# A change to a kernel

A Trainium2 kernel in raw Bass. Each change is traced through the code before it is run; then its result is given, and at the end why.

## The inputs

From the reference program:

~~~python
kernel_name = 'mk_vit_tower_cls_d2_tok_img1024_r4_108501'
~~~

The reference program's inputs, by name, type and shape:

~~~text
x: float32 [8, 1, 512, 256]
cls_tok: float32 [1, 1, 256]
L0_tok_w_qkv: float32 [768, 256]
L0_tok_b_qkv: float32 [768]
L0_tok_w_out: float32 [256, 256]
L0_tok_b_out: float32 [256]
L0_attn_W_alpha_w: float32 [256, 256]
L0_attn_W_alpha_b: float32 [256]
L0_attn_W_B_w: float32 [256, 256]
L0_attn_W_B_b: float32 [256]
L0_attn_W_C_w: float32 [256, 256]
L0_attn_W_C_b: float32 [256]
L0_attn_D_param: float32 [256]
L0_attn_ln_w: float32 [256]
L0_attn_ln_b: float32 [256]
L0_ffn_w1: float32 [1024, 256]
L0_ffn_conv_w: float32 [1024, 1, 3]
L0_ffn_conv_b: float32 [1024]
L0_ffn_w2: float32 [256, 1024]
L1_attn_W_in: float32 [1024, 256]
L1_attn_conv_w: float32 [512, 1, 4]
L1_attn_conv_b: float32 [512]
L1_attn_A_log: float32 [512, 16]
L1_attn_W_dt: float32 [512, 64]
L1_attn_b_dt: float32 [512]
L1_attn_W_B: float32 [16, 256]
L1_attn_W_C: float32 [16, 256]
L1_attn_W_out: float32 [256, 512]
L1_ffn_w_gate: float32 [1024, 256]
L1_ffn_w_up: float32 [1024, 256]
L1_ffn_w_down: float32 [256, 1024]
~~~

## The kernel

This version passes the check below. Parts that the changes do not touch are left out, as marked.

~~~python
from contextlib import ExitStack
import numpy as np
import concourse.bass as bass
from concourse import mybir
F32 = mybir.dt.float32
BF16 = mybir.dt.bfloat16
ALU = mybir.AluOpType
ACT = mybir.ActivationFunctionType
AX_X = mybir.AxisListType.X
RADD = bass.bass_isa.ReduceOp.add
B, S, D = 8, 512, 256
T = S + 1
P = 128
KT = D // P
H, HD = 16, 16
HG = 4
NG = H // HG
QT = S // P
HID = 1024
HT = HID // P
DI, NS, DTR = 512, 16, 64
DT = DI // P
PAIR = 2
TURNS = B // PAIR
EPS = 1e-5
QMAX = 127.0
ROUND = 1.5 * 2.0 ** 23
SPLIT = T // 2 + 1
CHUNKS = ((0, P), (P, P), (SPLIT, P), (SPLIT + P, P), (2 * P, 1))
BANK = 512
ROWS_MAX = 6 * HD
KROWS = ROWS_MAX + 3
Q_PARTS = (0, 0, 1, 0, 1, 2)
K_PARTS = (0, 1, 0, 2, 1, 0)
VEC = {}
# ... lines 36 to 41 left out
NVEC = _n
SETUP_POOL = 6
SETUP_DVE = 6 + 5 + 2 + 15 + 1
DVE_TILES = 5
POOL_F = (1, 2, 4, 5, 7)
POOL_G = (0, 2, 3, 5, 6)
def tile_count(shared, p, c):
    mine = [k for k in range(HT) if (k in shared) == (c in shared)]
    return p * len(mine) + mine.index(c) + 1
Q_STEPS = (3, 3, 4, 5)
GU_ORDER = ["G0", "G1"] + [n for c in range(HT - 2) for n in (f"G{c + 2}", f"U{c}")] + [f"U{HT - 2}", f"U{HT - 1}"]
def plan_fills():
    order = []
    def each(*names):
        for p in range(PAIR):
            order.extend((n, p) for n in names)
    def ln(q):
        each(f"mean{q}")
        each(f"var{q}")
    def quantiser(q):
        each(f"T{q}")
        each(f"I{q}", f"S{q}")
# ... lines 64 to 85 left out
FILLS = {}
for _i, _f in enumerate(plan_fills()):
    FILLS[_f] = (_i % 4, _i // 4)
NFILL = [sum(1 for s, _ in FILLS.values() if s == k) for k in range(4)]
NGRP = PAIR * NG
HEADS = PAIR * H
LAG_ST, LAG_PV = 6, 10
M_TILE = 1
STEPS = HEADS + LAG_PV
O_STEP = LAG_PV + H + 3
def plan_units():
    u = []
    for s in range(STEPS):
        for t in range(QT):
            if s < HEADS:
                u.append(("S", s, t))
            if t == M_TILE and s % HG == 0 and 0 < s <= HEADS:
                u.append(("M", s // HG - 1))
        if s in (O_STEP, O_STEP + 1):
            u.append(("O", 0, s - O_STEP))
    u += [("O", 1, 0), ("O", 1, 1)]
    return u
UNITS = {k: i for i, k in enumerate(plan_units())}
def build(nc, x, w, scratch, out):
    with ExitStack() as ctx:
        def sb(name, shape, dt=F32):
            return ctx.enter_context(nc.sbuf_tensor(name, shape, dt))
        signals = []
        def signal(name):
            signals.append(ctx.enter_context(nc.semaphore(name)))
            return signals[-1]
# ... lines 117 to 125 left out
        wout = sb("wout", [P, DT, D])
# ... lines 127 to 134 left out
        ident = sb("ident", [P, P])
# ... lines 136 to 146 left out
        big = sb("big", [P, 2 * (2 * HT * T + 16)])
# ... lines 148 to 159 left out
        def big8(p, n):
            o = p * 2 * W8 + n * W8
            return big[:, o:o + W8].rearrange("p (c t) -> p c t", c=HT)
        def big_un(p):
            o = p * 2 * W8
            return big[:, o:o + KT * T].rearrange("p (c t) -> p c t", c=KT)
        def big_sq(p):
            o = p * 2 * W8 + KT * T
            return big[:, o:o + KT * T].rearrange("p (c t) -> p c t", c=KT)
        def big4(p, n):
            o = p * 2 * W8 + 2 * KT * T + n * DT * T
            return big[:, o:o + DT * T].rearrange("p (c t) -> p c t", c=DT)
        def mid2(p, n):
            o = p * 4 * DT * T + n * KT * T
            return mid[:, o:o + KT * T].rearrange("p (c t) -> p c t", c=KT)
        def mid1(p, n):
            o = p * 4 * DT * T + n * T
            return mid[:, o:o + T]
        def mid4(p, n):
            o = p * 4 * DT * T + n * DT * T
            return mid[:, o:o + DT * T].rearrange("p (c t) -> p c t", c=DT)
        def mid_bf(p, n, c):
            o = p * 4 * DT * T + n * KT * T
            return mid[:, o:o + c * T // 2 + c % 2].bitcast(BF16)[:, 0:c * T].rearrange("p (c t) -> p c t", c=c)
        W4 = DT * S
        def st(n, i):
            o = (0, 3)[n] * W4 + i % (3, 2)[n] * W4
            return big[:, o:o + W4].rearrange("p (c t) -> p c t", c=DT)
        def c_row(i):
            o = 5 * W4 + (i % 2) * S
            return big[:, o:o + S]
        psum = ctx.enter_context(nc.psum_tensor("psum", [P, 8 * BANK], F32))
        def slot(name, p, rows=P):
            s, _ = FILLS[name, p]
            o = s * 2 * BANK + BANK - SPLIT
            return psum[0:rows, o:o + T]
        def flat_slot(name, p):
            s, _ = FILLS[name, p]
            return psum[:, s * 2 * BANK:s * 2 * BANK + BANK]
        def chunk(name, p, c):
            s, _ = FILLS[name, p]
            bank = psum[:, s * 2 * BANK:s * 2 * BANK + len(CHUNKS) * P].rearrange("p (c m) -> p c m", m=P)
            return bank[:, c]
        def unit(key):
            b = UNITS[key] % 3
            return psum[:, b * BANK:(b + 1) * BANK]
        def st_unit(v):
            o = (3 + 2 * (v % 2)) * BANK
            return psum[:, o:o + 2 * BANK].rearrange("p (k q) -> p k q", k=2)
        pv_bank = psum[:, 7 * BANK:8 * BANK]
        y_psum = psum[:, 0:4 * BANK].rearrange("p (c t) -> p c t", c=DT)
        c_psum = psum[:, 6 * BANK:7 * BANK]
        b_psum = psum[:, 7 * BANK:8 * BANK]
        def a_psum(j):
            o = (4 + j % 2) * BANK
            return psum[:, o:o + BANK]
        turn_start = ctx.enter_context(nc.semaphore("turn_start"))
        pe_done, act_done, dve_done, pool_done = (
            ctx.enter_context(nc.semaphore(f"{n}_done")) for n in ("pe", "act", "dve", "pool"))
        weights_in = ctx.enter_context(nc.semaphore("weights_in"))
        raw_in = ctx.enter_context(nc.semaphore("raw_in"))
        setup_pool = ctx.enter_context(nc.semaphore("setup_pool"))
        setup_dve = ctx.enter_context(nc.semaphore("setup_dve"))
        setup_act = ctx.enter_context(nc.semaphore("setup_act"))
        stored = ctx.enter_context(nc.semaphore("stored"))
        x_in = [ctx.enter_context(nc.semaphore(f"x_in{p}")) for p in range(PAIR)]
# ... lines 226 to 282 left out
        dt_ready = signal("dt_ready")
        dtx_ready = signal("dtx_ready")
        b_spread = signal("b_spread")
        c_spread = signal("c_spread")
        bc_first = signal("bc_first")
        first_full = signal("first_full")
        first_copied = signal("first_copied")
        first_state = signal("first_state")
        decay = signal("decay")
        c_copied = signal("c_copied")
        b_used = signal("b_used")
        scanned = signal("scanned")
        hc_ready = signal("hc_ready")
        y_summed = signal("y_summed")
        gated = signal("gated")
        h3_ready = signal("h3_ready")
        g_copied = signal("g_copied")
        g_pool = signal("g_pool")
        g_dve = signal("g_dve")
        g_silu = signal("g_silu")
        prod = signal("prod")
# ... lines 304 to 308 left out
        def col(name, k=0):
            return vec[:, VEC[name] + k:VEC[name] + k + 1]
        def q_of(q, p):
            return q * PAIR + p + 1
        def ln_of(q, p):
            return q_of(max(q - 1, 0), p)
        numbers = [sig.num for sig in signals]
        signal_range = range(min(numbers), max(numbers) + 1)
        def q_step(q, p, n):
            return PAIR * sum(Q_STEPS[:q]) + p * Q_STEPS[q] + n
        def q_inverse(q, p):
            return q_step(q, p, 4 if q == 3 else 2)
# ... lines 321 to 349 left out
        def wait_full(eng, name, p):
            s, n = FILLS[name, p]
            eng.wait_ge(full[s], n + 1)
# ... lines 353 to 355 left out
            def load_x(turn):
                for p in range(PAIR):
                    sp.dma_start(xin[:, p], x[turn * PAIR + p].rearrange("k p q -> p k q")).then_inc(x_in[p], 16)
# ... lines 359 to 371 left out
                def store_parts(p):
                    sp.wait_ge(qk_high, 4 * p + 4)
                    sp.wait_ge(qk_rest, 12 * p + 12)
                    sp.dma_start(scratch[p].rearrange("c t p q -> p c t q"), parts[p]).then_inc(parts_stored[p], 16)
                def stack_half(t):
                    for n, part in enumerate(Q_PARTS):
                        sp.dma_start(q_stack[HD * n:HD * n + HD, 8 * t:8 * t + 8, :],
                                     scratch[0, part, t].rearrange("(h d) q -> d h q", d=HD)).then_inc(stacked[0][t], 16)
                def stack_quarter(j):
                    r0 = j % 2 * HG * HD
                    for dst, slots, t0 in ((q_stack, Q_PARTS, 0), (k_stack, K_PARTS, 2)):
                        for n, part in enumerate(slots):
                            sp.dma_start(
                                dst[HD * n:HD * n + HD, HG * j:HG * j + HG, :],
                                scratch[1, part, t0 + j // 2, r0:r0 + HG * HD].rearrange(
                                    "(h d) q -> d h q", d=HD)).then_inc(stacked[1][j], 16)
                def stack_max(g):
                    sp.wait_ge(unit_free, UNITS["M", g] + 1)
                    h0 = HG * (g % NG)
                    for c in range(3):
                        sp.dma_start(q_stack[ROWS_MAX + c:ROWS_MAX + c + 1, h0:h0 + HG, :],
                                                   nm_rows[:, c, :]).then_inc(nm_stacked, 16)
# ... lines 394 to 422 left out
        def _(pe):
# ... lines 424 to 426 left out
            with pe.Fori(0, TURNS) as i:
                pe.wait_ge(turn_start, i + 1)
                pe.nop(nofuse=True)
                def slot_free(name, p):
                    s, n = FILLS[name, p]
                    if n:
                        sig, k = readers[in_slot[s, n - 1]]
                        pe.wait_ge(sig, k)
                def fill(name, p, products, rows=P):
                    slot_free(name, p)
                    o = slot(name, p, rows)
                    for a, b in ((0, SPLIT), (SPLIT, T)):
                        for n, (lhs, rhs) in enumerate(products):
                            mm = nc.tensor.matmul(o[:, a:b], lhs, rhs[:, a:b], start=(n == 0),
                                                  stop=(n == len(products) - 1))
                    mm.then_inc(full[FILLS[name, p][0]], 1)
                def layer_norm(q, stream):
                    for p in range(PAIR):
                        if q == 2:
                            pe.wait_ge(h1_ready, 2 * p + 2)
                        elif q == 3:
                            pe.wait_ge(h_ready, 2 * p + 2)
                        elif q == 4:
                            pe.wait_ge(h3_ready, 2 * p + 2)
                        else:
                            pe.wait_ge(cls_ready, p + 1)
                            pe.wait_ge(unit_free, UNITS["O", p, 1] + 1)
                        fill(f"mean{q}", p, [(mean_w[:, :], stream(p)[:, k]) for k in range(KT)])
                    for p in range(PAIR):
                        pe.wait_ge(ln_squared, ln_of(q, p))
                        sq = big_sq(p) if q == 3 else mid2(p, 2)
                        fill(f"var{q}", p, [(mean_w[:, :], sq[:, k]) for k in range(KT)])
                def token_maxima(q):
                    for p in range(PAIR):
                        pe.wait_ge(absmax_part, q_of(q, p))
                        slot_free(f"T{q}", p)
                        for c, (t0, n) in enumerate(CHUNKS):
                            mm = nc.tensor.transpose(chunk(f"T{q}", p, c)[0:n, :], mid1(p, 6)[:, t0:t0 + n], ident[:, :])
                        mm.then_inc(full[FILLS[f"T{q}", p][0]], 1)
                def token_rows(q):
                    for p in range(PAIR):
                        for name, which, step in (("I", 2, q_inverse(q, p)), ("S", 3, q_step(q, p, Q_STEPS[q]))):
                            pe.wait_ge(q_scale, step)
                            slot_free(f"{name}{q}", p)
                            o = slot(f"{name}{q}", p)
                            for c, (t0, n) in enumerate(CHUNKS):
                                mm = nc.tensor.matmul(o[:, t0:t0 + n], tok[0:n, p, which, c:c + 1].broadcast_to([n, P]),
                                                      ident[0:n, 0:n], start=True, stop=True)
                            mm.then_inc(full[FILLS[f"{name}{q}", p][0]], 1)
# ... lines 476 to 495 left out
                def unit_ready(key):
                    if UNITS[key] >= 3:
                        pe.wait_ge(unit_free, UNITS[key] - 2)
                def scores(h, t):
                    if t == 0 and h < H and h % 8 == 0:
                        pe.wait_ge(stacked[0][h // 8], 12 * 16)
                    if t == 0 and h >= H and h % HG == 0:
                        pe.wait_ge(stacked[1][h % H // HG], 12 * 16)
                    unit_ready(("S", h, t))
                    nc.tensor.matmul(unit(("S", h, t)), q_stack[0:ROWS_MAX, h % H, t * P:(t + 1) * P],
                                                  k_stack[0:ROWS_MAX, h % H, :], start=True, stop=True).then_inc(
                                                      unit_full, 1)
                def shifted(h, t):
                    v = 2 * h + t // 2
                    if h % HG == 0 and t == 0:
                        pe.wait_ge(nm_stacked, 48 * (h // HG + 1))
                    if t % 2 == 0 and v >= 2:
                        pe.wait_ge(probs_ready, v - 1)
                    mm = nc.tensor.matmul(st_unit(v)[:, t % 2], k_stack[0:KROWS, h % H, t * P:(t + 1) * P],
                                          q_stack[0:KROWS, h % H, :], start=True, stop=True)
                    if t % 2:
                        mm.then_inc(st_full, 1)
                def values(g, t):
                    if t == 0:
                        pe.wait_ge(probs_ready, 2 * HG * (g + 1))
                        if g:
                            pe.wait_ge(o_copied, g)
                    for j in range(HG):
                        mm = nc.tensor.matmul(pv_bank[32 * j:32 * j + 32, :], vaug[:, g // NG, t, HG * (g % NG) + j],
                                              probs[:, g % 2, j, t], start=(t == 0), stop=(t == QT - 1))
                    if t == QT - 1:
                        mm.then_inc(pv_done, 1)
                def project(p, c):
                    pe.wait_ge(o_normed, NG * (p + 1))
                    unit_ready(("O", p, c))
                    for g in range(NG):
                        mm = nc.tensor.matmul(unit(("O", p, c)), wo[:, g, c * P:(c + 1) * P], onorm[:, g],
                                              start=(g == 0), stop=(g == NG - 1))
                    mm.then_inc(unit_full, 1)
                for s in range(STEPS):
                    for t in range(QT):
# ... lines 537 to 542 left out
                        if t == M_TILE and s % HG == 0 and 0 < s <= HEADS:
# ... lines 544 to 546 left out
                            nc.tensor.transpose(unit(("M", g))[0:HG * QT, 0:P], negmax[:, g % 2],
                                                ident[:, :]).then_inc(unit_full, 1)
                    if s in (O_STEP, O_STEP + 1):
                        project(0, s - O_STEP)
# ... lines 551 to 588 left out
                for p in range(PAIR):
                    for c in range(DT):
                        fill(f"z{c}", p, [(wz[:, k, c * P:(c + 1) * P], big_un(p)[:, k]) for k in range(KT)])
                pe.wait_ge(z_silu, DT * PAIR)
                pe.wait_ge(bc_split, 6 * PAIR)
                pe.wait_ge(bc_first, 1)
                nc.tensor.matmul(c_psum[:, 0:PAIR * 32], ones96[:, :], bc0[:, :, :].rearrange("p b r -> p (b r)"),
                                 start=True, stop=True).then_inc(first_full, 1)
                def spread_row(k, r, o):
                    return nc.tensor.matmul(o, sel[:, r:r + 1].broadcast_to([96, P]), bcp[:, k // NS, 1:T],
                                            start=True, stop=True)
                def spread_b(k):
                    if k:
                        pe.wait_ge(b_used, k)
                    spread_row(k, k % NS, b_psum).then_inc(b_spread, 1)
                def spread_c(k):
                    if k:
                        pe.wait_ge(c_copied, k)
                    else:
                        pe.wait_ge(first_copied, 1)
                    spread_row(k, NS + k % NS, c_psum).then_inc(c_spread, 1)
                def add_y(k):
                    n = k % NS
                    pe.wait_ge(hc_ready, k + 1)
                    if n == 0 and k:
                        pe.wait_ge(gated, k // NS)
                    for c in range(DT):
                        mm = nc.tensor.matmul(y_psum[:, c], ident[:, :], st(1, k)[:, c], start=(n == 0),
                                              stop=(n == NS - 1))
                    mm.then_inc(y_summed, 1)
                spread_b(0)
                spread_c(0)
                spread_b(1)
                for k in range(PAIR * NS):
                    if k + 2 < PAIR * NS:
                        spread_b(k + 2)
                    if k + 1 < PAIR * NS:
                        spread_c(k + 1)
                    if k:
                        add_y(k - 1)
                add_y(PAIR * NS - 1)
                pe.wait_ge(gated, PAIR)
                pe.wait_ge(c_copied, NS * PAIR)
                pe.wait_ge(b_used, NS * PAIR)
                pe.wait_ge(scanned, DT * NS * PAIR)
                for p in range(PAIR):
                    for c in range(KT):
                        fill(f"w{c}", p, [(wout[:, k, c * P:(c + 1) * P], mid4(p, 0)[:, k]) for k in range(DT)])
                layer_norm(4, lambda p: hres[:, p])
                token_maxima(2)
                token_rows(2)
                for p in range(PAIR):
                    pe.wait_ge(q_ready, q_of(2, p))
                    for name in GU_ORDER:
                        wt, c = (wg if name[0] == "G" else wu), int(name[1])
                        fill(name, p, [(wt[:, k, c * P:(c + 1) * P], mid_bf(p, 1, 2)[:, k]) for k in range(KT)])
                token_maxima(3)
                token_rows(3)
# ... lines 647 to 654 left out
        def _(act):
            def run(o, a, func, **kw):
                return nc.scalar.activation(o, a, func, **kw)
            def load_ln_exp():
                nc.scalar.preload_act_table_set("natural_log_exp_and_others")
# ... lines 660 to 663 left out
            with act.Fori(0, TURNS) as i:
                act.wait_ge(turn_start, i + 1)
                act.nop(nofuse=True)
                def copy_rows(q):
                    for p in range(PAIR):
                        for n, name in enumerate(("I", "S")):
                            wait_full(act, f"{name}{q}", p)
                            run(mid1(p, 8 + n), slot(f"{name}{q}", p), ACT.Copy).then_inc(rows_copied, 1)
                def layer_norm(q):
                    for p in range(PAIR):
                        act.wait_ge(ln_centered, ln_of(q, p))
                        xc = big_un(p) if q == 3 else mid2(p, 0)
                        sq = big_sq(p) if q == 3 else mid2(p, 2)
                        run(sq, xc, ACT.Square).then_inc(ln_squared, 1)
                    if q == 0:
                        rstd(0, "var0", 14, scale=1.0 + EPS, bias=eps_sq[:, 0:1])
                        rstd(1, "var0", 15, bias=eps[:, 0:1])
                    else:
                        rstd(q, f"var{q}", 14, bias=eps[:, 0:1])
                def rstd(n, name, row, **kw):
                    for p in range(PAIR):
                        wait_full(act, name, p)
                        run(mid1(p, row), slot(name, p), ACT.Ln, **kw).then_inc(ln_rstd, 1)
                    for p in range(PAIR):
                        act.wait_ge(ln_rstd, 2 * PAIR * n + p + 1)
                        run(mid1(p, row), mid1(p, row), ACT.Exp, scale=-0.5).then_inc(ln_rstd, 1)
                load_ln_exp()
                for p in range(PAIR):
                    for c, name in enumerate(("q0", "q1", "k0", "k1")):
                        wait_full(act, name, p)
                        run(parts[p][:, 0, c], flat_slot(name, p), ACT.Identity,
                            bias=col("bq" if c < 2 else "bk", c % 2)).then_inc(qk_high, 1)
                act.wait_ge(parts_stored[0], 16)
                for t in range(2):
# ... lines 698 to 702 left out
                for s in range(LAG_ST, STEPS + 2):
                    h = s - LAG_ST
                    r, k = divmod(s - LAG_PV - HG + 1, HG)
                    for u in range(2):
# ... lines 707 to 715 left out
                        if r >= 0 and k == 0 and u == 1:
                            act.wait_ge(pv_done, r + 1)
                            if r:
                                act.wait_ge(o_normed, r)
                            run(osb[:, :], pv_bank, ACT.Copy).then_inc(o_copied, 1)
                    if r >= 0 and k == 1:
                        act.wait_ge(l_shuffled, r + 1)
# ... lines 723 to 747 left out
                for s in range(PAIR * HT + 5):
                    p, c = divmod(s, HT)
                    if s < PAIR * HT and c in POOL_F:
                        wait_full(act, f"f{c}", p)
                        run(big8(p, 0)[:, c], slot(f"f{c}", p), ACT.Copy).then_inc(f_copied, 1)
                    p, c = divmod(s - 2, HT)
                    if 0 <= p < PAIR:
                        act.wait_ge(f_pool if c in POOL_F else f_dve, tile_count(POOL_F, p, c))
                        run(big8(p, 1)[:, c], big8(p, 0)[:, c], ACT.Identity, bias=col("cb", c),
                                     scale=col("cw", 3 * c + 1)).then_inc(f_mid, 1)
# ... lines 758 to 764 left out
                for p in range(PAIR):
                    for c in range(DT):
                        wait_full(act, f"d{c}", p)
                        run(mid4(p, 2)[:, c], slot(f"d{c}", p), ACT.Identity, bias=col("bdt", c)).then_inc(sp_pre, 1)
                    act.wait_ge(sp_pre, DT * (p + 1))
                    run(mid4(p, 3), mid4(p, 2), ACT.Abs).then_inc(sp_act, 1)
                def first_tap(p, c):
                    wait_full(act, f"x{c}", p)
                    run(mid4(p, 0)[:, c], slot(f"x{c}", p), ACT.Identity, bias=col("mb", c),
                                  scale=col("mw", 4 * c + 3)).then_inc(m_tap0, 1)
                for p in range(PAIR):
                    act.wait_ge(sp_act, p + 1)
                    run(mid4(p, 3), mid4(p, 3), ACT.Exp, scale=-1.0).then_inc(sp_act, 1)
                for p in range(PAIR):
                    first_tap(0, 2 * p)
                    first_tap(0, 2 * p + 1)
                    act.wait_ge(sp_act, PAIR + p + 1)
                    run(big4(p, 0), mid4(p, 3), ACT.Ln, bias=1.0).then_inc(sp_act, 1)
                nc.scalar.preload_act_table(ACT.Silu)
                for c in range(DT):
                    first_tap(1, c)
                    act.wait_ge(m_tap, 3 * c + 3)
                    run(mid4(0, 0)[:, c], mid4(0, 0)[:, c], ACT.Silu).then_inc(m_silu, 1)
                for c in range(DT):
                    wait_full(act, f"z{c}", 0)
                    run(mid4(0, 1)[:, c], slot(f"z{c}", 0), ACT.Silu).then_inc(z_silu, 1)
                    act.wait_ge(m_tap, 3 * (DT + c) + 3)
                    run(mid4(1, 0)[:, c], mid4(1, 0)[:, c], ACT.Silu).then_inc(m_silu, 1)
                for c in range(DT):
                    wait_full(act, f"z{c}", 1)
                    run(mid4(1, 1)[:, c], slot(f"z{c}", 1), ACT.Silu).then_inc(z_silu, 1)
                load_ln_exp()
                act.wait_ge(first_full, 1)
                run(first[:, :, :].rearrange("p b r -> p (b r)"), c_psum[:, 0:PAIR * 32], ACT.Copy).then_inc(
                    first_copied, 1)
                act.wait_ge(dt_ready, PAIR)
                act.wait_ge(bc_split, 6 * PAIR)
                for p in range(PAIR):
                    for n in range(NS):
                        k = NS * p + n
                        for c in range(DT):
                            j = DT * k + c
                            if j >= 2:
                                act.wait_ge(scanned, j - 1)
                            run(a_psum(j), mid4(p, 2)[:, c, 1:T], ACT.Exp,
                                         scale=aneg[:, c * NS + n:c * NS + n + 1]).then_inc(decay, 1)
                            if c == 1:
                                if k >= 2:
                                    act.wait_ge(hc_ready, k - 1)
                                act.wait_ge(c_spread, k + 1)
                                run(c_row(k), c_psum, ACT.Copy).then_inc(c_copied, 1)
                layer_norm(4)
                nc.scalar.preload_act_table(ACT.Silu)
                copy_rows(2)
                for s in range(PAIR * HT + 2):
                    p, c = divmod(s, HT)
                    if s < PAIR * HT and c in POOL_G:
                        wait_full(act, f"G{c}", p)
                        run(big8(p, 0)[:, c], slot(f"G{c}", p), ACT.Copy).then_inc(g_copied, 1)
                    p, c = divmod(s - 2, HT)
                    if p >= 0:
                        act.wait_ge(g_pool if c in POOL_G else g_dve, tile_count(POOL_G, p, c))
                        run(big8(p, 0)[:, c], big8(p, 0)[:, c], ACT.Silu).then_inc(g_silu, 1)
                copy_rows(3)
# ... lines 829 to 832 left out
        def _(dve):
            V = nc.vector
            def affine2(o, a, s1, s2, op0, op1=ALU.bypass):
                return V.tensor_scalar(o, a, s1, s2, op0, op1)
            def over_channels(row, tiles=KT):
                return row.unsqueeze(1).broadcast_to([P, tiles, T])
# ... lines 839 to 850 left out
            for n, raw in enumerate(raws):
                V.tensor_reduce(wsum[:, n:n + 1], raw, AX_X, ALU.add, apply_absolute_value=True).then_inc(setup_dve, 1)
                done += 1
            dve.wait_ge(setup_pool, SETUP_POOL + 1)
# ... lines 855 to 876 left out
            with dve.Fori(0, TURNS) as i:
                dve.wait_ge(turn_start, i + 1)
                dve.nop(nofuse=True)
                def layer_norm(q, stream):
                    xc = [big_un(p) if q == 3 else mid2(p, 0) for p in range(PAIR)]
                    for p in range(PAIR):
                        wait_full(dve, f"mean{q}", p)
                        V.tensor_tensor(xc[p], stream(p), over_channels(slot(f"mean{q}", p)),
                                        ALU.subtract).then_inc(ln_centered, 1)
                    for p in range(PAIR):
                        dve.wait_ge(ln_rstd, 2 * PAIR * q + PAIR + p + 1)
                        o = mid2(p, 1) if q == 0 else xc[p]
                        V.tensor_tensor(o, xc[p], over_channels(mid1(p, 14)), ALU.mult).then_inc(ln_normed, 1)
                    if q == 0:
                        for p in range(PAIR):
                            dve.wait_ge(ln_rstd, 3 * PAIR + p + 1)
                            V.tensor_tensor(xc[p], xc[p], over_channels(mid1(p, 15)), ALU.mult).then_inc(ln_normed, 1)
                def absmax(q, p, a):
                    V.tensor_reduce(mid1(p, 6), a.rearrange("p c t -> p t c"), AX_X, ALU.max,
                                    apply_absolute_value=True).then_inc(absmax_part, 1)
                def scales(q, p):
                    wait_full(dve, f"T{q}", p)
# ... lines 899 to 906 left out
                    def next_step(ins):
                        nonlocal n
                        ins.then_inc(q_scale, 1)
                        n += 1
                        dve.wait_ge(q_scale, q_step(q, p, n))
# ... lines 912 to 923 left out
                def quantise(q, p, a, y, o, tiles):
                    dve.wait_ge(rows_copied, 2 * q_of(q, p) - 1)
                    n = DVE_TILES if tiles == HT else tiles
                    V.tensor_tensor(y[:, 0:n], a[:, 0:n], over_channels(mid1(p, 8), n), ALU.mult).then_inc(q_scaled, 1)
                    dve.wait_ge(q_scaled, q_of(q, p))
                    if n < tiles:
                        affine2(o[:, 0:n], y[:, 0:n], ROUND, ROUND, ALU.add, ALU.subtract).then_inc(q_first, 1)
                        dve.wait_ge(pool_scaled, PAIR * (q // 2) + p + 1)
                    rest = slice(n if n < tiles else 0, tiles)
                    affine2(o[:, rest], y[:, rest], ROUND, ROUND, ALU.add, ALU.subtract).then_inc(q_ready, 1)
                def add_ffn(f, name):
                    for p in range(PAIR):
                        dve.wait_ge(rows_copied, 2 * q_of(2 * f + 1, p))
                        for c in range(KT):
                            wait_full(dve, f"{name}{c}", p)
                            V.tensor_tensor(mid2(p, 2)[:, c], slot(f"{name}{c}", p), mid1(p, 9), ALU.mult).then_inc(
                                res_scaled, 1)
                        for c in range(KT):
                            dve.wait_ge(res_scaled, 2 * PAIR * f + 2 * p + c + 1)
                            V.tensor_tensor(hres[:, p, c], hres[:, p, c], mid2(p, 2)[:, c], ALU.add).then_inc(
                                h_ready, 1)
# ... lines 945 to 947 left out
                def split_qk(p, c, name):
                    k = 4 * p + c
                    hi, mi, lo = (parts[p][:, n, c] for n in range(3))
                    dve.wait_ge(qk_high, k + 1)
                    V.scalar_tensor_tensor(out=qkf[:, p, c], in0=flat_slot(name, p),
                                           scalar=col("bq" if c < 2 else "bk", c % 2), in1=hi, op0=ALU.add,
                                           op1=ALU.subtract).then_inc(qk_rest, 1)
                    dve.wait_ge(qk_rest, 3 * k + 1)
                    V.tensor_copy(mi, qkf[:, p, c]).then_inc(qk_rest, 1)
                    dve.wait_ge(qk_rest, 3 * k + 2)
                    V.tensor_tensor(lo, qkf[:, p, c], mi, ALU.subtract).then_inc(qk_rest, 1)
# ... lines 959 to 967 left out
                def take_max(h, t):
                    dve.wait_ge(unit_full, UNITS["S", h, t] + 1)
                    k = h % HG * QT + t
                    if k == 0 and h >= 2 * HG:
                        dve.wait_ge(unit_full, UNITS["M", h // HG - 2] + 1)
                    V.tensor_reduce(negmax[:, h // HG % 2, k:k + 1], unit(("S", h, t)), AX_X, ALU.max,
                                    negate=True).then_inc(unit_free, 1)
                def split_max(g):
                    whole, rest = (unit(("M", g))[0:HG * QT, P * n:P * n + P] for n in range(2))
                    dve.wait_ge(unit_full, UNITS["M", g] + 1)
                    if g:
                        dve.wait_ge(nm_stacked, 48 * g)
                    V.tensor_copy(nm_rows[:, 0], whole).then_inc(nm_done, 1)
                    dve.wait_ge(nm_done, 3 * g + 1)
                    V.tensor_tensor(rest, whole, nm_rows[:, 0], ALU.subtract).then_inc(nm_done, 1)
                    dve.wait_ge(nm_done, 3 * g + 2)
                    V.tensor_copy(nm_rows[:, 1], rest).then_inc(nm_done, 1)
                    dve.wait_ge(nm_done, 3 * g + 3)
                    V.tensor_tensor(nm_rows[:, 2], rest, nm_rows[:, 1], ALU.subtract).then_inc(unit_free, 1)
# ... lines 987 to 1074 left out
                V.tensor_tensor(bc0[:, :, :], sel[:, :].unsqueeze(1).broadcast_to([96, PAIR, 32]),
                                bcp[:, :, 0:1].broadcast_to([96, PAIR, 32]), ALU.mult).then_inc(bc_first, 1)
                for p in range(PAIR):
                    dve.wait_ge(sp_act, PAIR + p + 1)
                    affine2(big4(p, 1), mid4(p, 3), 1.0, 1.0, ALU.add, ALU.subtract).then_inc(sp_round, 1)
                for p in range(PAIR):
                    for c in range(DT):
# ... lines 1082 to 1090 left out
                for p in range(PAIR):
                    flat = mid4(p, 2).rearrange("p c t -> p (c t)")
                    dve.wait_ge(sp_sum, 2 * p + 2)
                    V.scalar_tensor_tensor(out=flat, in0=flat, scalar=0.0,
                                                       in1=big4(p, 1).rearrange("p c t -> p (c t)"),
                                                       op0=ALU.max, op1=ALU.add).then_inc(dt_ready, 1)
                dve.wait_ge(dt_ready, PAIR)
                def spread(k):
                    dve.wait_ge(b_spread, k + 1)
                    if k >= 3:
                        dve.wait_ge(hc_ready, k - 2)
                    V.tensor_tensor(st(0, k), mid4(k // NS, 3)[:, :, 1:T],
                                    b_psum.unsqueeze(1).broadcast_to([P, DT, S]), ALU.mult).then_inc(b_used, 1)
                def gate(p):
                    dve.wait_ge(y_summed, NS * (p + 1))
                    V.tensor_tensor(mid4(p, 0)[:, :, 1:T], y_psum, mid4(p, 1)[:, :, 1:T], ALU.mult).then_inc(gated, 1)
                dve.wait_ge(first_copied, 1)
                for p in range(PAIR):
                    V.tensor_tensor(bxc0[:, p], first[:, p, 0:NS], first[:, p, NS:2 * NS], ALU.mult).then_inc(
                        first_state, 1)
                dve.wait_ge(first_state, PAIR)
                V.tensor_reduce(s0[:, :], bxc0[:, :, :], AX_X, ALU.add).then_inc(first_state, 1)
                dve.wait_ge(dtx_ready, PAIR)
                dve.wait_ge(first_state, PAIR + 1)
                for p in range(PAIR):
                    x0 = mid4(p, 3)[:, :, 0]
                    V.tensor_tensor(b0[:, p], x0.unsqueeze(1).broadcast_to([P, NS, DT]),
                                    first[:, p, 0:NS].unsqueeze(2).broadcast_to([P, NS, DT]), ALU.mult).then_inc(
                                        first_state, 1)
                    V.scalar_tensor_tensor(out=mid4(p, 0)[:, :, 0], in0=x0, scalar=s0[:, p:p + 1],
                                           in1=mid4(p, 1)[:, :, 0], op0=ALU.mult, op1=ALU.mult).then_inc(first_state, 1)
                dve.wait_ge(first_state, 3 * PAIR + 1)
                spread(0)
                for k in range(PAIR * NS):
                    p, n = divmod(k, NS)
                    if k + 1 < PAIR * NS:
                        spread(k + 1)
                    if n == 1 and p:
                        gate(p - 1)
                    dve.wait_ge(b_used, k + 1)
                    for c in range(DT):
                        dve.wait_ge(decay, DT * k + c + 1)
                        V.tensor_tensor_scan(st(0, k)[:, c], a_psum(DT * k + c), st(0, k)[:, c], b0[:, p, n, c:c + 1],
                                             ALU.mult, ALU.add).then_inc(scanned, 1)
                gate(PAIR - 1)
                for p in range(PAIR):
                    for c in range(KT):
                        wait_full(dve, f"w{c}", p)
                        V.tensor_tensor(hres[:, p, c], hres[:, p, c], slot(f"w{c}", p), ALU.add).then_inc(h3_ready, 1)
                layer_norm(4, lambda p: hres[:, p])
                for p in range(PAIR):
                    dve.wait_ge(ln_normed, q_of(4, p))
                    absmax(2, p, mid2(p, 0))
                for p in range(PAIR):
# ... lines 1145 to 1172 left out
        def _(pool):
            G = nc.gpsimd
            G.memset(ident[:, :], 0.0).then_inc(setup_pool, 1)
            G.memset(sel[:, :], 0.0).then_inc(setup_pool, 1)
            pool.wait_ge(setup_pool, 2)
            G.affine_select(out=ident[:, :], in_=ident[:, :], compare_op=ALU.not_equal, fill=1.0, base=0,
                            pattern=[[-1, P]], channel_multiplier=1).then_inc(setup_pool, 1)
            for c in range(3):
                pool.wait_ge(setup_pool, 3 + c)
                G.affine_select(out=sel[:, :], in_=sel[:, :], compare_op=ALU.not_equal, fill=1.0, base=-32 * c,
                                pattern=[[-1, 32]], channel_multiplier=1).then_inc(setup_pool, 1)
            pool.wait_ge(setup_dve, 11)
            G.partition_all_reduce(wtot[:, :], wsum[:, :], P, RADD).then_inc(setup_pool, 1)
            pool.wait_ge(setup_dve, SETUP_DVE)
            with pool.Fori(0, TURNS) as i:
                pool.wait_ge(turn_start, i + 1)
                pool.nop(nofuse=True)
                G.memset(k_stack[ROWS_MAX:KROWS, :, :], 1.0).then_inc(pads, 1)
                pool.wait_ge(pads, 1)
                G.memset(vaug[:, :, :, :, HD:32].rearrange("p b k h e -> p (b k h) e"), 1.0).then_inc(pads, 1)
                for g in range(NGRP):
                    pool.wait_ge(l_inverse, 2 * g + 2)
                    r = onorm[:, g % NG]
                    G.tensor_tensor(lsum[:, :], lsum[:, :], r, ALU.mult).then_inc(o_steps, 1)
                    pool.wait_ge(o_steps, 3 * g + 1)
                    G.tensor_scalar(lsum[:, :], lsum[:, :], -1.0, 2.0, ALU.mult, ALU.add).then_inc(o_steps, 1)
                    G.tensor_tensor(r, osb[:, :], r, ALU.mult).then_inc(o_steps, 1)
                    pool.wait_ge(o_steps, 3 * g + 3)
                    G.tensor_tensor(r, r, lsum[:, :], ALU.mult).then_inc(o_normed, 1)
                for p in range(PAIR):
                    if p == 0:
                        pool.wait_ge(pv_done, NGRP)
                    G.memset(mid2(p, 3)[:, :, 0:1], 0.0).then_inc(pads, 1)
                for p in range(PAIR):
                    pool.wait_ge(rows_copied, 2 * q_of(0, p))
                    for c in POOL_F:
                        pool.wait_ge(f_copied, tile_count(POOL_F, p, c))
                        G.tensor_tensor(big8(p, 0)[:, c], big8(p, 0)[:, c], mid1(p, 9), ALU.mult).then_inc(f_pool, 1)
                for p in range(PAIR):
                    pool.wait_ge(rows_copied, 2 * q_of(1, p) - 1)
                    G.tensor_tensor(
                        big8(p, 0)[:, DVE_TILES:], big8(p, 1)[:, DVE_TILES:],
                        mid1(p, 8).unsqueeze(1).broadcast_to([P, HT - DVE_TILES, T]), ALU.mult).then_inc(pool_scaled, 1)
                for p in range(PAIR):
                    e, u1 = mid4(p, 3), big4(p, 1)
                    pool.wait_ge(sp_round, p + 1)
                    G.tensor_tensor(u1, e, u1, ALU.subtract).then_inc(sp_sum, 1)
                    pool.wait_ge(sp_act, 2 * PAIR + p + 1)
                    pool.wait_ge(sp_sum, 2 * p + 1)
                    G.tensor_tensor(u1, big4(p, 0), u1, ALU.add).then_inc(sp_sum, 1)
                for p in range(PAIR):
                    pool.wait_ge(dt_ready, p + 1)
                    pool.wait_ge(m_silu, DT * (p + 1))
                    G.tensor_tensor(mid4(p, 3), mid4(p, 2), mid4(p, 0), ALU.mult).then_inc(dtx_ready, 1)
                for p in range(PAIR):
                    for n in range(NS):
                        k = NS * p + n
                        pool.wait_ge(scanned, DT * (k + 1))
                        pool.wait_ge(c_copied, k + 1)
                        if k >= 2:
                            pool.wait_ge(y_summed, k - 1)
                        G.tensor_tensor(st(1, k), st(0, k), c_row(k).unsqueeze(1).broadcast_to([P, DT, S]), ALU.mult).then_inc(
                            hc_ready, 1)
                for p in range(PAIR):
                    pool.wait_ge(rows_copied, 2 * q_of(2, p))
                    for c in POOL_G:
                        pool.wait_ge(g_copied, tile_count(POOL_G, p, c))
                        G.tensor_tensor(big8(p, 0)[:, c], big8(p, 0)[:, c], mid1(p, 9), ALU.mult).then_inc(g_pool, 1)
                for p in range(PAIR):
                    pool.wait_ge(rows_copied, 2 * q_of(3, p) - 1)
                    G.tensor_tensor(
                        big8(p, 0)[:, DVE_TILES:], big8(p, 1)[:, DVE_TILES:],
                        mid1(p, 8).unsqueeze(1).broadcast_to([P, HT - DVE_TILES, T]), ALU.mult).then_inc(pool_scaled, 1)
                pool.wait_ge(pool_scaled, 2 * PAIR)
                pool.drain().then_inc(pool_done, 1)
_WEIGHTS = ["w1", "w2", "wg", "wu", "wd", "wq", "wk", "wv", "wo", "wa", "wB", "wC", "wx", "wz", "wbc", "wout", "wdt",
            "vec", "bv"]
def kernel(**inputs):
# ... lines 1251 to 1287 left out
    x = nc.dram_tensor("in_x", (B, KT, P, S), F32, kind="ExternalInput").ap()
    w = {}
    for name in _WEIGHTS:
        arrays[f"in_{name}"] = _np.ascontiguousarray(ws[name])
        w[name] = nc.dram_tensor(f"in_{name}", ws[name].shape, F32, kind="ExternalInput").ap()
    scratch = nc.dram_tensor("scratch", (PAIR, 3, 4, P, S), BF16, kind="Internal").ap()
    out = nc.dram_tensor("out_0", (B, KT, P, T), F32, kind="ExternalOutput").ap()
# ... lines 1295 to 1299 left out
~~~

## The check

Each version is built for the chip and then run in the instruction-level simulator with its race detector on. The run must end, and the outputs must be finite and agree with the reference within bounds. A version can fail by a data race, a semaphore race, a deadlock, NaN or inf, wrong values, a read of memory that it has not written, or a refusal by the build. The simulator fills memory that was never written with NaN and refuses most reads of bytes that still belong to an earlier tile.

## Change 1, to the kernel above

~~~diff
--- before.py
+++ after.py
@@ -93,6 +93,8 @@
 M_TILE = 1
 STEPS = HEADS + LAG_PV
 O_STEP = LAG_PV + H + 3
+TAIL_DVE = 2
+TAIL_ORDER = (2, 0, 3, 1)
 def plan_units():
     u = []
     for s in range(STEPS):
@@ -188,6 +190,11 @@
         def c_row(i):
             o = 5 * W4 + (i % 2) * S
             return big[:, o:o + S]
+        def b_row(i):
+            o = 5 * W4 + 2 * S + (i % 2) * S
+            return big[:, o:o + S]
+        def b_dve(k):
+            return DT - 1 - k % 2
         psum = ctx.enter_context(nc.psum_tensor("psum", [P, 8 * BANK], F32))
         def slot(name, p, rows=P):
             s, _ = FILLS[name, p]
@@ -291,6 +298,11 @@
         decay = signal("decay")
         c_copied = signal("c_copied")
         b_used = signal("b_used")
+        b_copied = signal("b_copied")
+        b_pool = signal("b_pool")
+        tail_pool = signal("tail_pool")
+        tail_dve = signal("tail_dve")
+        y_tail = signal("y_tail")
         scanned = signal("scanned")
         hc_ready = signal("hc_ready")
         y_summed = signal("y_summed")
@@ -600,6 +612,7 @@
                 def spread_b(k):
                     if k:
                         pe.wait_ge(b_used, k)
+                        pe.wait_ge(b_copied, k)
                     spread_row(k, k % NS, b_psum).then_inc(b_spread, 1)
                 def spread_c(k):
                     if k:
@@ -626,14 +639,26 @@
                         spread_c(k + 1)
                     if k:
                         add_y(k - 1)
-                add_y(PAIR * NS - 1)
-                pe.wait_ge(gated, PAIR)
+                pe.wait_ge(gated, PAIR - 1)
+                pe.wait_ge(scanned, DT * NS * PAIR)
+                def project(p, c):
+                    fill(f"w{c}", p, [(wout[:, k, c * P:(c + 1) * P], mid4(p, 0)[:, k]) for k in range(DT)])
+                project(0, 0)
+                for n, c in enumerate(TAIL_ORDER):
+                    if c < TAIL_DVE:
+                        pe.wait_ge(tail_pool, c + 1)
+                    else:
+                        pe.wait_ge(tail_dve, c - TAIL_DVE + 1)
+                    nc.tensor.matmul(y_psum[:, c], ident[:, :], st(1, PAIR * NS - 1)[:, c], start=False,
+                                     stop=True).then_inc(y_tail, 1)
                 pe.wait_ge(c_copied, NS * PAIR)
                 pe.wait_ge(b_used, NS * PAIR)
-                pe.wait_ge(scanned, DT * NS * PAIR)
-                for p in range(PAIR):
-                    for c in range(KT):
-                        fill(f"w{c}", p, [(wout[:, k, c * P:(c + 1) * P], mid4(p, 0)[:, k]) for k in range(DT)])
+                pe.wait_ge(b_copied, NS * PAIR)
+                pe.wait_ge(tail_dve, DT - TAIL_DVE)
+                project(0, 1)
+                pe.wait_ge(gated, PAIR - 1 + DT)
+                project(1, 0)
+                project(1, 1)
                 layer_norm(4, lambda p: hres[:, p])
                 token_maxima(2)
                 token_rows(2)
@@ -799,6 +824,12 @@
                     first_copied, 1)
                 act.wait_ge(dt_ready, PAIR)
                 act.wait_ge(bc_split, 6 * PAIR)
+                def copy_b(k):
+                    if k >= 2:
+                        act.wait_ge(b_pool, k - 1)
+                    act.wait_ge(b_spread, k + 1)
+                    run(b_row(k), b_psum, ACT.Copy).then_inc(b_copied, 1)
+                copy_b(0)
                 for p in range(PAIR):
                     for n in range(NS):
                         k = NS * p + n
@@ -813,6 +844,8 @@
                                     act.wait_ge(hc_ready, k - 1)
                                 act.wait_ge(c_spread, k + 1)
                                 run(c_row(k), c_psum, ACT.Copy).then_inc(c_copied, 1)
+                                if k + 1 < PAIR * NS:
+                                    copy_b(k + 1)
                 layer_norm(4)
                 nc.scalar.preload_act_table(ACT.Silu)
                 copy_rows(2)
@@ -1099,11 +1132,23 @@
                     dve.wait_ge(b_spread, k + 1)
                     if k >= 3:
                         dve.wait_ge(hc_ready, k - 2)
-                    V.tensor_tensor(st(0, k), mid4(k // NS, 3)[:, :, 1:T],
-                                    b_psum.unsqueeze(1).broadcast_to([P, DT, S]), ALU.mult).then_inc(b_used, 1)
+                    m = b_dve(k)
+                    V.tensor_tensor(st(0, k)[:, 0:m], mid4(k // NS, 3)[:, 0:m, 1:T],
+                                    b_psum.unsqueeze(1).broadcast_to([P, m, S]), ALU.mult).then_inc(b_used, 1)
                 def gate(p):
                     dve.wait_ge(y_summed, NS * (p + 1))
                     V.tensor_tensor(mid4(p, 0)[:, :, 1:T], y_psum, mid4(p, 1)[:, :, 1:T], ALU.mult).then_inc(gated, 1)
+                def finish_scan():
+                    k = PAIR * NS - 1
+                    dve.wait_ge(c_spread, k + 1)
+                    dve.wait_ge(y_summed, k - 1)
+                    for c in range(TAIL_DVE, DT):
+                        dve.wait_ge(scanned, DT * k + c + 1)
+                        V.tensor_tensor(st(1, k)[:, c], st(0, k)[:, c], c_psum, ALU.mult).then_inc(tail_dve, 1)
+                    for n, c in enumerate(TAIL_ORDER):
+                        dve.wait_ge(y_tail, n + 1)
+                        V.tensor_tensor(mid4(PAIR - 1, 0)[:, c, 1:T], y_psum[:, c], mid4(PAIR - 1, 1)[:, c, 1:T],
+                                        ALU.mult).then_inc(gated, 1)
                 dve.wait_ge(first_copied, 1)
                 for p in range(PAIR):
                     V.tensor_tensor(bxc0[:, p], first[:, p, 0:NS], first[:, p, NS:2 * NS], ALU.mult).then_inc(
@@ -1130,9 +1175,11 @@
                     dve.wait_ge(b_used, k + 1)
                     for c in range(DT):
                         dve.wait_ge(decay, DT * k + c + 1)
+                        if c == b_dve(k):
+                            dve.wait_ge(b_pool, k + 1)
                         V.tensor_tensor_scan(st(0, k)[:, c], a_psum(DT * k + c), st(0, k)[:, c], b0[:, p, n, c:c + 1],
                                              ALU.mult, ALU.add).then_inc(scanned, 1)
-                gate(PAIR - 1)
+                finish_scan()
                 for p in range(PAIR):
                     for c in range(KT):
                         wait_full(dve, f"w{c}", p)
@@ -1224,15 +1271,31 @@
                     pool.wait_ge(dt_ready, p + 1)
                     pool.wait_ge(m_silu, DT * (p + 1))
                     G.tensor_tensor(mid4(p, 3), mid4(p, 2), mid4(p, 0), ALU.mult).then_inc(dtx_ready, 1)
-                for p in range(PAIR):
-                    for n in range(NS):
-                        k = NS * p + n
-                        pool.wait_ge(scanned, DT * (k + 1))
-                        pool.wait_ge(c_copied, k + 1)
-                        if k >= 2:
-                            pool.wait_ge(y_summed, k - 1)
-                        G.tensor_tensor(st(1, k), st(0, k), c_row(k).unsqueeze(1).broadcast_to([P, DT, S]), ALU.mult).then_inc(
-                            hc_ready, 1)
+                def spread_pool(k):
+                    m = b_dve(k)
+                    if k >= 3:
+                        pool.wait_ge(hc_ready, k - 2)
+                    pool.wait_ge(b_copied, k + 1)
+                    G.tensor_tensor(st(0, k)[:, m:DT], mid4(k // NS, 3)[:, m:DT, 1:T],
+                                    b_row(k).unsqueeze(1).broadcast_to([P, DT - m, S]), ALU.mult).then_inc(b_pool, 1)
+                pool.wait_ge(dtx_ready, PAIR)
+                spread_pool(0)
+                spread_pool(1)
+                for k in range(PAIR * NS - 1):
+                    pool.wait_ge(scanned, DT * (k + 1))
+                    pool.wait_ge(c_copied, k + 1)
+                    if k >= 2:
+                        pool.wait_ge(y_summed, k - 1)
+                    G.tensor_tensor(st(1, k), st(0, k), c_row(k).unsqueeze(1).broadcast_to([P, DT, S]), ALU.mult).then_inc(
+                        hc_ready, 1)
+                    if k + 2 < PAIR * NS:
+                        spread_pool(k + 2)
+                k = PAIR * NS - 1
+                pool.wait_ge(c_copied, k + 1)
+                pool.wait_ge(y_summed, k - 1)
+                for c in range(TAIL_DVE):
+                    pool.wait_ge(scanned, DT * k + c + 1)
+                    G.tensor_tensor(st(1, k)[:, c], st(0, k)[:, c], c_row(k), ALU.mult).then_inc(tail_pool, 1)
                 for p in range(PAIR):
                     pool.wait_ge(rows_copied, 2 * q_of(2, p))
                     for c in POOL_G:
~~~

### Trace

1. Hunks in order.
- Constants `TAIL_DVE = 2`, `TAIL_ORDER = (2, 0, 3, 1)`.
- `b_row(i)`: two SBUF rows in `big`. `b_dve(k)`: 3 for even k, 2 for odd k.
- Signals `b_copied`, `b_pool`, `tail_pool`, `tail_dve`, `y_tail`.
- PE: `spread_b` also waits `b_copied`. The last `add_y` becomes four matmuls, and the `w` fills are split around them.
- ACT: `copy_b` copies `b_psum` (bank 7) to `b_row`.
- DVE: `spread` covers tiles 0..m-1, the scan waits `b_pool`, and `finish_scan` replaces the last gate.
- Pool: `spread_pool` covers tiles m..3. The product loop stops at k=30, and two tail products follow.

2. Space of `b_row`. T=513 and W4=2048. `c_row` covers 10240..11264 and `b_row` covers 11264..12288. `big` holds 2*(2*8*513+16)=16448 floats. `st(1,1)` ends at 10240, so the rows are disjoint from both stacks. The previous tenant is `big4(1,0)`; with W8=4104, it covers 10260..12312. Its reader is Pool's `G.tensor_tensor(u1, big4(p, 0), u1, ALU.add)`. DVE waits `sp_sum` for that before raising `dt_ready`, and ACT waits `dt_ready, PAIR` before `copy_b(0)`. The reuse is ordered.

3. Do Pool's first writes into `st(0,0)` and `st(0,1)` hit live `big_un`? The z matmuls read `big_un`. PE waits `z_silu` before `spread_b(0)`, ACT waits `b_spread`, and Pool waits `b_copied`. The chain closes it. The operand `mid4(p,3)` is Pool's own product, covered by `pool.wait_ge(dtx_ready, PAIR)`.

4. First trips. PE raises `b_spread`=1. ACT `copy_b(0)` gives `b_copied`=1, and DVE `spread(0)` writes tiles 0..2 (`b_used`=1). Pool writes tile 3 from `b_row(0)` (`b_pool`=1). PE `spread_b(1)` needs both readers at 1. DVE `spread(1)` writes tiles 0..1, then scans k=0; at c=3 it waits `b_pool` 1. ACT issues decays 0 and 1, `c_row(0)`, then `copy_b(1)`, which needs only `b_spread` 2. Pool `spread_pool(1)` needs `b_copied` 2, then product 0 waits `scanned` 4. No cycle appears.

5. Middle trip, k=10. At c=1 ACT needs `scanned` 40, `hc_ready` 9 and `c_spread` 11. `copy_b(11)` then needs `b_pool` 10 and `b_spread` 12. PE supplied `c_spread` 11 and `b_spread` 12 by its trip 9. Pool issues `spread_pool(10)` after product 8 and needs `b_copied` 11, raised in ACT trip 9. PE trip 10 issues `spread_b(12)`, needing `b_used` 12 and `b_copied` 12, from DVE's `spread(11)` and ACT trip 10. Product 8 needs `y_summed` 7, from `add_y(6)` in PE trip 7. Every supplier precedes its user.

6. Buffer reuse. `st(0,k)` has three slots: DVE and Pool both wait `hc_ready, k - 2`, meaning product k-3 is finished. Product k-3 itself followed `scanned` 4(k-2), so the old scans are done. `b_row` has two slots: `copy_b(k)` waits `b_pool, k - 1`, so `spread_pool(k-2)` has read the row. `b_psum` is rewritten only after both `b_used, k` and `b_copied, k`. Within one k, DVE's and Pool's tiles meet at m without overlap, and the scan waits `b_used, k + 1` for the lower part and `b_pool, k + 1` at tile m.

7. Engine legality. Pool's new operands `b_row`, `mid4`, `st` and `c_row` are all SBUF. DVE's new multiplies have one PSUM input each: `b_psum`, `c_psum` or `y_psum[:, c]`. The Trainium skill's PSUM page allows at most one tensor input from PSUM, which these meet.

8. Counts at the end. `hc_ready` now reaches 31; printed waits need at most 31, in `add_y(30)`. `y_summed` reaches 31; Pool and DVE need 30, and `gate(0)` needs 16. `gated` reaches 1+4=5, equal to `PAIR - 1 + DT`. `b_copied` reaches 32, as PE's last wait asks. The new names are made through `signal(...)`, so they enter `signal_range`; the clearing lines are left out.

9. Tail values. `add_y(30)` has n=14, so the group opened at k=16 is still open. The tail matmuls use `start=False`, which accumulates while the bits of banks 0..3 stay set. `st(1,31)` shares its slot with `st(1,29)`; Pool and DVE both wait `y_summed` 30, so `add_y(29)` has read it. PE takes c=2 after `tail_dve` 1, c=0 after `tail_pool` 1, c=3 after `tail_dve` 2, and c=1 after `tail_pool` 2. These match the issue orders 2,3 on DVE and 0,1 on Pool. DVE's n-th gate waits `y_tail` n+1 and reads the same c. While it reads bank 2, PE may write bank 0, which is another bank.

10. Does `project(0, 0)` strike a live bank? It is issued with banks 0..3 holding y and after `scanned` 128, so banks 4 and 5 are free. Safety needs fill (`w0`,0) in slot 2. The lines of `plan_fills` that decide this are left out. The waits fit slots 2,3,0,1: the second fill follows the readers of banks 6 and 7 (`c_copied`, `b_used`, `b_copied`, `tail_dve`), and the p=1 fills follow all four gates. This is consistent but not proved. `project` redefines an earlier function, but printed uses of the old one are emitted earlier. Fill order is still (0,0),(0,1),(1,0),(1,1), so the `full` counts stand.

11. PE data for `w`. `mid4(0,0)` is complete at `gated` 1, and `mid4(1,0)` at `gated` 5. Column 0 was written earlier on DVE, before `first_state` 3*PAIR+1 was awaited. Later reuse of `st` and `c_row` follows `tail_pool`, PE, `y_tail` and `gated`.

12. Do two engines meet in one bank? DVE `spread(k)` and ACT `copy_b(k)` both wait only `b_spread, k + 1` and both read bank 7. At the end DVE's `c_psum` reads and ACT's `c_row(31)` copy can both read bank 6. The PSUM page of the Trainium skill says ScalarE-read with VectorE-read on one bank and quadrant raises `PSUM_COLLISION` on hardware. No wait separates these reads. They are two reads, so no byte depends on their order. The check is a simulator with a race detector, and nothing printed shows that it refuses read against read. This stays open as the chief risk.

13. Weighing. The handshakes for `b_row`, the stack slots and the tail all close, and no cycle or count mismatch was found. The riskiest new write is `project(0, 0)` beside live y banks, resting on `pe.wait_ge(scanned, DT * NS * PAIR)` and an unseen slot number. The concurrent reads of banks 7 and 6 come next. The forecast is a pass, with a bank conflict as the likeliest alternative.

Verdict before the run: it passes the check (chance of passing: 73 in 100).

### Result

The version failed with a data race.

~~~text
PsumBankConflict: PSUM bank conflict (core 0): DVE READ(psum) and the earlier Activation READ(psum) both use PSUM bank 7, partitions 0-31, and nothing orders them: the earlier instruction is Activation instruction #233 and engine DVE is only synchronized with Activation instructions through #232.
Prior Instruction I-2750 : ACT Activation wait:S[b_spread]>=1 out=[dt.float32@big_set+11264:[[16448, 128], [1, 512]]] in=[dt.float32@psum_set+3584:[[4096, 128], [1, 512]], 0, 1, 0] func=ActivationFunctionType.Copy  update:S[b_copied]++1
Current Instruction I-4059 : DVE TensorTensor wait:S[b_spread]>=1 out=[dt.float32@big_set:[[16448, 128], [1, 1536]]] in=[dt.float32@mid_set+6157:[[16416, 128], [513, 3], [1, 512]], dt.float32@psum_set+3584:[[4096, 128], [0, 3], [1, 512]]] op=AluOpType.mult  update:S[b_used]++1
~~~

## Trying a fix

Step 12 found it: Activation #233 is `copy_b(0)`, and DVE, synchronized through #232, is `spread(0)`; both wait `b_spread` 1 and read bank 7. DVE must await `b_copied`; PE already orders the next copy. Step 12's bank 6 pair gets an explicit `c_copied` wait.

~~~diff
--- before.py
+++ after.py
@@ -1131,4 +1131,5 @@
                 def spread(k):
                     dve.wait_ge(b_spread, k + 1)
+                    dve.wait_ge(b_copied, k + 1)
                     if k >= 3:
                         dve.wait_ge(hc_ready, k - 2)
@@ -1142,4 +1143,5 @@
                     k = PAIR * NS - 1
                     dve.wait_ge(c_spread, k + 1)
+                    dve.wait_ge(c_copied, k + 1)
                     dve.wait_ge(y_summed, k - 1)
                     for c in range(TAIL_DVE, DT):
~~~

`spread(k)` now follows `copy_b(k)`, and `copy_b(k + 1)` follows `spread(k)` through `b_used` and PE's `b_spread`. No cycle appears: `spread(k + 1)` needs the copy of ACT trip k, whose first two decays need only scans of trip k-1. `c_copied` reaches 32 before the last two decays. The remaining risk is a hidden fault in the tail, above all the likely but unprinted slot of `project(0, 0)`. Chance of passing: 80 in 100.

The patched version passed the check.

The pass confirms that the bank 7 pair was the reported fault and that no fault behind it stops the check; the patched version was not run on a chip. The `b_copied` wait cures it and gives up the overlap of the two readers: `spread(k)` now also inherits `copy_b(k)`'s wait on `b_pool`. Waiting `b_used, k + 1` in `copy_b` would order the same two reads the other way round. "DVE must await `b_copied`" is stricter than the rule, which needs only one of the two orders. No run tested the `c_copied` wait alone, so its need is not proven.

## Why change 1 failed

The message reports two reads of bank 7 with nothing to order them. The Trainium skill's PSUM page gives the rule for the chip: a ScalarE read beside a VectorE read of one bank and quadrant raises `PSUM_COLLISION`, and the readers mostly get wrong data. Before the change DVE alone read `b_psum`, so PE's wait on `b_used` was enough. On a chip the fault appears when the reads overlap; this kernel was not run on one.

The trace in hindsight. Step 12 found the pair and the skill's rule, then set it aside: "nothing printed shows that it refuses read against read". The printed check names "a data race" and does not say how it treats two reads, but the cited page includes reads against reads. "Both wait only `b_spread, k + 1`" is loose for later k: `copy_b` also waits `b_pool` from k=2 and `spread` also waits `hc_ready` from k=3, but neither wait orders the two reads of one k. "They are two reads, so no byte depends on their order" is false on the chip by that page.

Step 12 errs on bank 6 as well: "No wait separates these reads". DVE's first tail product waits `scanned` 4*31+2+1 = 127. That scan needs `decay` 127, issued on ACT after the `c_row(31)` copy, and the PSUM page calls ScalarE's queue strict FIFO. Those reads are therefore likely ordered already; the patched version's `c_copied` wait makes the order explicit.

Step 13 ranked `project(0, 0)` above the real fault, and the passing run reports nothing there. The counts in steps 5, 6 and 8 hold on recount.

To carry over. When a change lets a second engine read or write a PSUM bank in the same quadrant, look for an order between the two accesses, by a direct wait or through a chain of waits. Two waits on the same producer's semaphore do not alone give that order, and the conflict stands even though neither reader writes.
